# A change to a kernel

A Trainium2 kernel in raw Bass. Each change is traced through the code before it is run; then its result is given, and at the end why.

## The inputs

The reference program's inputs, by name, type and shape:

~~~text
x: float32 [8, 128, 128]
cond_8: float32 [8, 8]
L0_cond_W_base: float32 [128, 128]
L0_cond_b_base: float32 [128]
L0_cond_As: float32 [8, 16, 128]
L0_cond_Bs: float32 [8, 128, 16]
L0_ffn_router_w: float32 [8, 128]
L0_ffn_w1: float32 [8, 512, 128]
L0_ffn_b1: float32 [8, 512]
L0_ffn_w2: float32 [8, 128, 512]
L0_ffn_b2: float32 [8, 128]
L1_cond_W_up: float32 [8, 256, 128]
L1_cond_b_up: float32 [8, 256]
L1_cond_W_gate: float32 [8, 256, 128]
L1_cond_b_gate: float32 [8, 256]
L1_cond_W_down: float32 [8, 128, 256]
L1_cond_b_down: float32 [8, 128]
L1_ffn_Wg: float32 [128, 8]
L1_ffn_W1: float32 [8, 128, 512]
L1_ffn_b1: float32 [8, 512]
L1_ffn_W2: float32 [8, 512, 128]
L1_ffn_b2: float32 [8, 128]
~~~

## The kernel

This version passes the check below. Parts that the changes do not touch are left out, as marked.

~~~python
from contextlib import ExitStack
import numpy as np
import concourse.bass as bass
from concourse import mybir
P = 128
T, C = 1024, 128
NC = T // P
E = 8
R = 16
F = 512
NF = F // P
FW = F + NF
H = 256
K = 2
LORA_SCALE = 32.0 / R
RING = 4
WB_RING = 4
NB = K * T // P
NPAIR = NB + E - 1
CAP = 256
NH = CAP // P
ROW = C + E
PLANES = 6
NJ = P // E
DIGITS = [2.0 ** -(5 + 4 * s) for s in range(6)]
STEPS = len(DIGITS)
NEG = -3.0e38
F32 = mybir.dt.float32
BF16 = mybir.dt.bfloat16
I32 = mybir.dt.int32
I16 = mybir.dt.int16
U32 = mybir.dt.uint32
ALU = mybir.AluOpType
ACT = mybir.ActivationFunctionType
AX = mybir.AxisListType
_WIDTHS = [("ident", P), ("tri", P), ("iota", P), ("rev", E), ("pcol", 1), ("lt", NC * E), ("le", E),
           ("slotj", NPAIR), ("dval", K * NC), ("cval", NC), ("same", P), ("coarse", 2), ("steps", STEPS)]
_AT, _n = {}, 0
for _name, _w in _WIDTHS:
    _AT[_name] = (_n, _n + _w)
    _n += _w
CONSTS = _n
BO, RT, CR, WB, LA, BB = 0, P, P + E, P + 2 * E, 2 * P + 2 * E, 3 * P + 2 * E
FIRST = BB + 1
B2R, C2R, CNR = 0, E * C, 2 * E * C
ROWS = CNR + NC * E
WU, WG, WD, BU, BG, BD = 0, H, 2 * H, 3 * H, 3 * H + 2, 3 * H + 4
CW = 3 * H + 5
def constants():
    t = np.zeros((P, CONSTS), np.float32)
    p = np.arange(P)
    def put(name, v):
        a, b = _AT[name]
        t[:, a:b] = v
# ... lines 55 to 58 left out
    put("pcol", p[:, None])
    held = np.arange(NC * E) % E
    _n = NC * E
    a, b = _AT["lt"]
    t[:_n, a:b] = held[:, None] < held[None, :]
    a, b = _AT["le"]
    t[:_n, a:b] = held[:, None] <= np.arange(E)[None, :]
    put("slotj", P * np.arange(NPAIR)[None, :] + p[:, None])
    k, c = np.meshgrid(np.arange(K), np.arange(NC), indexing="ij")
    put("dval", (P * c + T * k).reshape(1, -1))
    put("cval", P * np.arange(NC)[None, :])
    put("same", p[:, None] // NJ == p[None, :] // NJ)
    put("coarse", (p[:, None] % NJ + 1 + NJ * np.arange(2)[None, :]) * DIGITS[0])
    put("steps", (p[:, None] % NJ + 1) * np.array(DIGITS)[None, :])
    return t
def adaln_moe(nc, xT, x, first, second, rows, w1, w2, cond_w, gate_w, v1, c1, v2, consts, out):
    with ExitStack() as ctx:
        def sb(name, shape, dt=F32):
            return ctx.enter_context(nc.sbuf_tensor(name, shape, dt))
        def sem(name):
            return ctx.enter_context(nc.semaphore(name))
        rows0 = nc.dram_tensor("rows0", (T, C), F32).ap()
        rows1 = nc.dram_tensor("rows1", (T, ROW), F32).ap()
        picked = nc.dram_tensor("picked", (K * T, C), F32).ap()
        plane = [nc.dram_tensor(f"plane{e}", (T, C), F32).ap() for e in range(PLANES)]
        bank = [ctx.enter_context(nc.psum_tensor(f"bank{i}", [P, 512], F32)) for i in range(8)]
        xT_sb = sb("xT_sb", [P, T])
        x_sb = sb("x_sb", [P, NC, C])
        first_sb = sb("first_sb", [P, FIRST])
        bT_sb = first_sb[:, BO:BO + E * R]
        rt_sb = first_sb[:, RT:RT + E]
        cr_sb = first_sb[:, CR:CR + NC]
        wb_sb = first_sb[:, WB:WB + C]
        a_sb = first_sb[:, LA:LA + C]
        bb_sb = first_sb[:, BB:BB + 1]
        b_sb = sb("b_sb", [P, C])
        w1_sb = sb("w1_sb", [P, E * FW])
        w2_sb = sb("w2_sb", [P, E * NF * C])
        b2_sb = sb("b2_sb", [P, E * C])
        cw_sb = sb("cw_sb", [P, NC, CW])
        gw_sb = sb("gw_sb", [P, P])
        v1_sb = sb("v1_sb", [P, E, F])
        c1_sb = sb("c1_sb", [P, E * NF])
        v2_sb = sb("v2_sb", [P, E, NF, C])
        c2b_sb = sb("c2b_sb", [P, E, C])
        cst = sb("cst", [P, CONSTS])
        crow_sb = sb("crow_sb", [1, NC * E])
        crow = crow_sb[:].rearrange("p (b e) -> p b e", e=E)
        def const(name):
            a, b = _AT[name]
            return cst[:, a:b]
        tri = sb("tri", [P, P], BF16)
        iota = sb("iota", [P, P], BF16)
# ... lines 112 to 114 left out
        same = sb("same", [P, P], BF16)
        cr2 = sb("cr2", [P, NC])
        m1s = sb("m1s", [P, NC, E])
        gmat = sb("gmat", [P, 2, NC, E])
        bsc = sb("bsc", [P, T])
        w_eff = sb("w_eff", [P, T])
# ... lines 121 to 135 left out
        paire = sb("paire", [P, NPAIR])
        pairm = sb("pairm", [P, NPAIR])
        exi = sb("exi", [1, NPAIR], I32)
        psel = sb("psel", [P, K, NC, E])
        posk = sb("posk", [P, K * NC], I16)
        blk = sb("blk", [P, K * NC], I16)
        loc = sb("loc", [P, K * NC], I16)
        slot1h = sb("slot1h", [P, P, K * NC], BF16)
        blk1h = sb("blk1h", [P, K * NC, NB], BF16)
        blkv = sb("blkv", [P, K * NC, 2, NB], BF16)
        idxf = sb("idxf", [P, NB])
        sidx = sb("sidx", [P, NB], I32)
        gidx = sb("gidx", [P, NB], I32)
        shifted = sb("shifted", [P, NC, E])
        expd = sb("expd", [P, NC, E])
        zsum = sb("zsum", [P, NC])
        dif2 = sb("dif2", [P, NC])
        scrap = sb("scrap", [P, 1])
        wt = sb("wt", [P, K, NC])
        den = sb("den", [P, NC])
# ... lines 156 to 163 left out
        cols0 = y0[:, 0:NC].rearrange("p c d -> p (c d)").bitcast(BF16).rearrange("p (s i) -> p s i", i=K * NC)
        cols1 = xT_sb[:].bitcast(BF16).rearrange("p (s i) -> p s i", i=K * NC)
# ... lines 166 to 204 left out
        xsT = xg[:].rearrange("p i r -> p (i r)")[:, 0:NB * P]
        xgT = sb("xgT", [P, 2, CAP])
        h1T = sb("h1T", [P, 2, NF, CAP])
        yb = sb("yb", [P, 2, NH, C])
        Y1_RING = NC // NH
        y1 = x_sb[:].rearrange("p (r h) c -> p r h c", h=NH)
        in_first, in_xT, in_const, in_second, in_w1, in_w2, in_x, in_cw = (sem(n) for n in (
            "in_first", "in_xT", "in_const", "in_second", "in_w1", "in_w2", "in_x", "in_cw"))
        in_gw, in_v, in_crow, in_b2, in_c2b = sem("in_gw"), sem("in_v"), sem("in_crow"), sem("in_b2"), sem("in_c2b")
        dve = sem("dve_steps")
        consts_ready = sem("consts_ready")
        cexp_ready = sem("cexp_ready")
        cr2_ready, m1_ready, m1s_ready, g_ready, gmat_ready, logits = (sem(n) for n in (
            "cr2_ready", "m1_ready", "m1s_ready", "g_ready", "gmat_ready", "logits"))
        bsc_ready, w_summed, w_eff_ready, cols_ready = (sem(n) for n in (
            "bsc_ready", "w_summed", "w_eff_ready", "cols_ready"))
        hlf1h_ready, hlfv_ready = sem("hlf1h_ready"), [sem("hlfv_ready_0"), sem("hlfv_ready_1")]
        blk1h_ready, blkv_ready = sem("blk1h_ready"), [sem("blkv_ready_0"), sem("blkv_ready_1")]
        projected, c_tok_ready, rows0_written = sem("projected"), sem("c_tok_ready"), sem("rows0_written")
        mask_ready, prefix, onehots, slots = (sem(n) for n in ("mask_ready", "prefix", "onehots", "slots"))
        idx_ready, exi_ready, shift_ready, exp_ready = (sem(n) for n in (
            "idx_ready", "exi_ready", "shift_ready", "exp_ready"))
        held_in, held_ready, sidx_ready, pairm_ready, y0_cleared, yt_ready = (sem(n) for n in (
            "held_in", "held_ready", "sidx_ready", "pairm_ready", "y0_cleared", "yt_ready"))
        gathered = [sem(f"gathered_{q}") for q in range(RING)]
        x_turned, xsT_ready, w1_now_ready, h_ready, hT_ready, y_ready, y_kept, scattered, xa_ready = (
            sem(n) for n in ("x_turned", "xsT_ready", "w1_now_ready", "h_ready", "hT_ready",
                             "y_ready", "y_kept", "scattered", "xa_ready"))
        PIECES = [(0, 1), (1, 4), (4, NC)]
# ... lines 234 to 247 left out
        AHEAD = 4
        GATHERS_AHEAD = 5
        block = ctx.enter_context(nc.Block())
        @block.sync
        def _(sp):
            def load(dst, src, s):
                sp.dma_start(dst, src).then_inc(s, 16)
            load(first_sb[:], first, in_first)
            load(xT_sb[:], xT, in_xT)
            load(cst[:], consts, in_const)
            load(b_sb[:], second, in_second)
            load(crow_sb[:], rows[:, CNR:CNR + NC * E], in_crow)
            load(w1_sb[:], w1, in_w1)
            W2H = 6 * NF * C
            load(w2_sb[:, 0:W2H], w2[:, 0:W2H], in_w2)
            for g in range(2):
                sp.wait_ge(c_tok_ready, g + 1)
                load(rows0.rearrange("(c p) d -> p c d", p=P)[:, 4 * g:4 * g + 4], c_tok[:, 4 * g:4 * g + 4],
                     rows0_written)
            load(w2_sb[:, W2H:], w2[:, W2H:], in_w2)
            load(b2_sb[:], rows[:, B2R:B2R + E * C].to_broadcast([P, E * C]), in_b2)
            def load_cond(b):
                e = sp.value_load(cexp[0:1, b:b + 1], min_val=0, max_val=E - 1)
                load(cw_sb[:, b], cond_w[bass.ds(e, 1)].rearrange("o p w -> (o p) w"), in_cw)
            load(gw_sb[:], gate_w, in_gw)
            load(c1_sb[:], c1, in_gw)
            sp.wait_ge(cexp_ready, 1)
            for e in range(E):
                sp.wait_ge(x_turned, 2 * e + 1)
                load_cond(e)
                sp.wait_ge(x_turned, 2 * e + 2)
                load(v1_sb[:, e], v1[:, e * F:(e + 1) * F], in_v)
                load(v2_sb[:, e].rearrange("p f c -> p (f c)"), v2[:, e * NF * C:(e + 1) * NF * C], in_v)
            load(x_sb[:], x.rearrange("(c p) d -> p c d", p=P), in_x)
            load(c2b_sb[:].rearrange("p e c -> p (e c)"), rows[:, C2R:C2R + E * C].to_broadcast([P, E * C]), in_c2b)
            sp.wait_ge(scattered, NB * 16)
            for h, (c0, c1_) in enumerate(PIECES):
                load(got[:, 0, c0:c1_], picked.rearrange("(k c p) d -> k p c d", p=P, k=K)[0, :, c0:c1_], got_in[h])
            sp.wait_ge(x1_ready, NC)
            sp.wait_ge(zero_ready, 1)
            for e in range(PLANES):
                load(plane[e].rearrange("(p r) d -> p (r d)", p=P), zero, zeroed)
            sp.wait_ge(row_ready, NC)
            sp.wait_ge(sc_ready, 2)
            load(rows1.rearrange("(c p) d -> p c d", p=P), row[:], rows1_written)
            for e in range(PLANES):
                sp.wait_ge(added[e], 16 * NH)
                load(part[e].rearrange("p (c d) -> p c d", d=C), plane[e].rearrange("(c p) d -> p c d", p=P), part_in[e])
            for g in range(2):
                sp.wait_ge(out_ready, g + 1)
                load(out.rearrange("(c p) d -> p c d", p=P)[:, 4 * g:4 * g + 4], x1[:, 4 * g:4 * g + 4], out_done)
            sp.wait_ge(out_done, 32)
        @block.gpsimd
        def _(pool):
            pool.wait_ge(idx_ready, 1)
            pool.wait_ge(rows0_written, 32)
            def rows_at(idx, i):
                return bass.IndirectOffsetOnAxis(ap=idx[:, i:i + 1].bitcast(U32), axis=0)
            def gather(b):
                if b >= RING:
                    pool.wait_ge(x_turned, b - RING + 1)
                pool.indirect_dma_start(out=xs[:, b % RING], out_offset=None, in_=rows0,
                                        in_offset=rows_at(gidx, b)).then_inc(gathered[b % RING], 16)
            def scatter(b):
                pool.wait_ge(y_kept, min(b + E, NPAIR))
                pool.indirect_dma_start(out=picked, out_offset=rows_at(sidx, b), in_=y0[:, b],
                                        in_offset=None).then_inc(scattered, 16)
            LAG = 13
            for b in range(NB):
                gather(b)
                if b == LAG:
                    pool.wait_ge(sidx_ready, 1)
                if b >= LAG:
                    scatter(b - LAG)
            for b in range(NB - LAG, NB):
                scatter(b)
            pool.wait_ge(got_in[0], 32)
            pool.memset(zero, 0.0).then_inc(zero_ready, 1)
            pool.iota(iota_t, [[1, T]], base=0, channel_multiplier=0,
                      allow_small_or_imprecise_dtypes=True).then_inc(iota_ready, 1)
            def gather1(e):
                pool.wait_ge(idx1_ready, e + 1)
                for h in range(NH):
                    i = e * NH + h
                    pool.indirect_dma_start(out=xg[:, i], out_offset=None, in_=rows1,
                                            in_offset=rows_at(idx1, i)).then_inc(gathered1[e], 16)
            def add(e):
                for h in range(NH):
                    pool.wait_ge(y1_kept, NH * e + h + 1)
                    i = e * NH + h
                    pool.indirect_dma_start(out=plane[e], out_offset=rows_at(idx1, i), in_=y1[:, e % Y1_RING, h],
                                            in_offset=None).then_inc(added[e], 16)
            pool.wait_ge(hlf1h_ready, 1)
            pool.tensor_tensor(hlfv[:, :, :, 1], hlf1h[:].rearrange("p (c e) h -> p c e h", e=E),
                               const("cval").unsqueeze(2).unsqueeze(3).to_broadcast([P, NC, E, NH]), ALU.mult).then_inc(hlfv_ready[1], 1)
            pool.wait_ge(rows1_written, 16)
            for e in range(GATHERS_AHEAD):
                gather1(e)
            pool.wait_ge(zeroed, 16 * PLANES)
            for e in range(PLANES):
                add(e)
                if e + GATHERS_AHEAD < E:
                    gather1(e + GATHERS_AHEAD)
        @block.tensor
        def _(pe):
            ident = const("ident")
            def keep_warm(out_bank, n):
                for _ in range(n):
                    pe.matmul(out_bank[:], ones[:], ones[:].unsqueeze(1).to_broadcast([P, 4, P]), start=True, stop=True)
            pe.wait_ge(consts_ready, 1)
            keep_warm(bank[7], 6)
            pe.wait_ge(in_first, 16)
            pe.matmul(bank[0][:, 0:E], bT_sb, rt_sb, start=True, stop=True).then_inc(m1_ready, 1)
            keep_warm(bank[7], 1)
            rt_all = rt_sb.unsqueeze(1).to_broadcast([P, NC, E])
            pe.matmul(bank[1][:, 0:NC * E], wb_sb, rt_all, start=True, stop=False)
            pe.wait_ge(m1s_ready, 1)
            pe.matmul(bank[1][:, 0:NC * E], a_sb, m1s[:].rearrange("p b e -> p (b e)"), start=False, stop=True)
            pe.matmul(bank[1][:, NC * E:2 * NC * E], bb_sb.to_broadcast([P, P]), rt_all, start=True, stop=True).then_inc(g_ready, 1)
            keep_warm(bank[7], 3)
            pe.wait_ge(in_xT, 16)
            pe.wait_ge(gmat_ready, 1)
            for c in range(NC):
                mm = pe.matmul(bank[4][:, E * c:E * c + E], xT_sb[:, P * c:P * c + P], gmat[:, 0, c], start=True, stop=True)
            mm.then_inc(logits, 1)
            pe.wait_ge(in_const, 16)
            for g in range(2):
                pe.matmul(bank[2 + g][:], wb_sb, ident.unsqueeze(1).to_broadcast([P, 4, P]), start=True, stop=False)
            def sum_weights(g):
                pe.wait_ge(bsc_ready, 4 * g + 4)
                pe.matmul(bank[2 + g][:], a_sb, bsc[:, 512 * g:512 * g + 512], start=False, stop=True).then_inc(w_summed, 1)
            def project(g):
                pe.wait_ge(w_eff_ready, g + 1)
                for c in range(4 * g, 4 * g + 4):
                    mm = pe.matmul(bank[5 + g][:, P * (c % 4):P * (c % 4) + P], xT_sb[:, P * c:P * c + P],
                                   w_eff[:, P * c:P * c + P], start=True, stop=True)
                mm.then_inc(projected, 1)
            def running_counts(out_ap, m, width, last=True):
                pe.matmul(out_ap[:, 0:NC * width], tri[:], m[:, 0:NC * width], start=True, stop=False)
                for d in range(1, NC):
                    pe.matmul(out_ap[:, d * width:NC * width], ones[:], m[:, 0:(NC - d) * width],
                              start=False, stop=last and d == NC - 1)
            sum_weights(0)
            sum_weights(1)
            pe.wait_ge(mask_ready, 1)
            m0 = mask[:].rearrange("p c e -> p (c e)")
            pe.matmul(bank[0][0:NC * E, 0:1], m0, ones[:, 0:1], start=True, stop=True).then_inc(held_in, 1)
            running_counts(bank[7][:, 0:NC * E], m0, E, last=False)
            pe.wait_ge(held_ready, 1)
            held_all = held[0:NC * E].to_broadcast([NC * E, P])
            pe.matmul(bank[7][:, 0:NC * E], held_all, ltle[0:NC * E, 0:NC * E], start=False, stop=True)
            pe.matmul(bank[0][:, 0:E], held_all, ltle[0:NC * E, NC * E:NC * E + E], start=True, stop=True).then_inc(prefix, 1)
            project(0)
            project(1)
            keep_warm(bank[3], 3)
            for blkv_part in blkv_ready:
                pe.wait_ge(blkv_part, 1)
            pe.wait_ge(onehots, 1)
            for i in range(K * NC):
                mm = pe.matmul(bank[1][:, 0:2 * NB], slot1h[:, :, i], blkv[:, i].rearrange("p v b -> p (v b)"),
                               start=(i == 0), stop=(i == K * NC - 1))
            mm.then_inc(slots, 1)
            keep_warm(bank[3], 24)
            def turn_x(b):
                pe.wait_ge(gathered[b % RING], 16 * (b // RING) + 16)
                if b >= 2:
                    pe.wait_ge(xsT_ready, b - 1)
                pe.transpose(bank[b % 2][:, 0:P], xs[:, b % RING], ident).then_inc(x_turned, 1)
            expert = {}
            def load_expert(j):
                expert[j] = pe.value_load(exi[0:1, j:j + 1], min_val=max(0, j - NB + 1), max_val=min(j, E - 1))
            def up(j):
                pe.wait_ge(w1_now_ready, j + 1)
                pe.wait_ge(xsT_ready, min(j, NB - 1) + 1)
                if j >= 2:
                    pe.wait_ge(hT_ready, j - 1)
                e = expert[j]
                for f in range(NF):
                    mm = pe.matmul(bank[2 + j % 2][:, P * f:P * f + P], w1_now[:, j % WB_RING, P * f:P * f + P],
                                   xsT[:, bass.ds((j - e) * P, P)], start=True, stop=True)
                mm.then_inc(h_ready, 1)
            def down0(j):
                e = expert[j]
                pe.wait_ge(hT_ready, j + 1)
                if j >= 2:
                    pe.wait_ge(yt_ready, j - 1)
                for f in range(NF):
                    mm = pe.matmul(bank[6 + j % 2][:, 0:C], hT[:, j % 2, P * f:P * f + P],
                                   w2_sb[:, bass.ds(e * (NF * C) + f * C, C)], start=(f == 0), stop=(f == NF - 1))
                mm.then_inc(y_ready, 1)
            pe.wait_ge(exi_ready, 1)
            load_expert(0)
            for j in range(NPAIR + 2):
                if j < NB:
                    turn_x(j)
                if 0 <= j - 1 < NPAIR:
                    up(j - 1)
                    if j < NPAIR:
                        load_expert(j)
                if j == 2:
                    pe.wait_ge(in_w2, 32)
                if 0 <= j - 2 < NPAIR:
                    down0(j - 2)
            keep_warm(bank[0], 26)
            pe.wait_ge(in_cw, 16 * NC)
            def turn_x1(b):
                pe.wait_ge(x1_ready, b + 1)
                if b >= 1:
                    pe.wait_ge(x1T_ready, b)
                pe.transpose(bank[0][:, 0:P], x1[:, b], ident).then_inc(x1_turned, 1)
            def up_gate(b):
                pe.wait_ge(x1T_ready, b + 1)
                if b >= 2:
                    pe.wait_ge(hid_ready, b - 1)
                for m in range(4):
                    mm = pe.matmul(bank[2 + b % 2][:, P * m:P * m + P], cw_sb[:, b, P * m:P * m + P], x1T[:, b % 2],
                                   start=True, stop=True)
                mm.then_inc(upgate, 1)
            def down1(b):
                pe.wait_ge(hid_ready, b + 1)
                if b >= 2:
                    pe.wait_ge(dT_ready, b - 1)
                for h in range(2):
                    mm = pe.matmul(bank[4 + b % 2][:, 0:P], cw_sb[:, b, WD + P * h:WD + P * h + P],
                                   hid[:, b % 2, h], start=(h == 0), stop=(h == 1))
                mm.then_inc(down, 1)
            def turn_d(b):
                pe.wait_ge(dT_ready, b + 1)
                if b >= 1:
                    pe.wait_ge(row_ready, b)
                pe.transpose(bank[6][:, 0:P], dT[:, P * b:P * b + P], ident).then_inc(d_turned, 1)
                if b >= 2:
                    pe.wait_ge(tanh_ready, b - 1)
                pe.matmul(bank[(7, 1)[b % 2]][:, 0:P], gw_sb[:], dT[:, P * b:P * b + P],
                          start=True, stop=True).then_inc(logits1, 1)
            pe.wait_ge(in_gw, 32)
            for b in range(NC + 3):
# ... lines 485 to 514 left out
            def find_slots(e):
                pe.wait_ge(onehot1, e + 1)
                if e:
                    pe.wait_ge(idx1_ready, e)
                for c in range(NC):
                    mm = pe.matmul(bank[1][:, 0:2 * NH], one1[:, e % 2, :, c],
                                   hlfv[:, c, e].rearrange("p v h -> p (v h)"), start=(c == 0), stop=(c == NC - 1))
                mm.then_inc(slots1, 1)
            def turn_xg(e):
                pe.wait_ge(gathered1[e], 16 * NH)
                if e >= 1:
                    pe.wait_ge(xgT_ready, e)
                for h in range(NH):
                    mm = pe.transpose(bank[0][:, P * h:P * h + P], xg[:, e * NH + h, 0:C], ident)
                mm.then_inc(xg_turned, 1)
            def up1(e, h):
                pe.wait_ge(xgT_ready, e + 1)
                u = 2 * e + h
                if u >= 3:
                    pe.wait_ge(h1T_ready, 2 * (u - 3) + 2)
                for f in range(2):
                    fc = 2 * h + f
                    mm = pe.matmul(bank[2 + u % 3][:, CAP * f:CAP * f + CAP], v1_sb[:, e, P * fc:P * fc + P],
                                   xgT[:, e % 2], start=True, stop=True)
                mm.then_inc(h1_ready, 1)
            def down_e(e):
                pe.wait_ge(h1T_ready, 4 * (e + 1))
                for h in range(NH):
                    if e >= 1:
                        pe.wait_ge(y1_ready, NH * (e - 1) + h + 1)
                    for f in range(NF):
                        mm = pe.matmul(bank[6 + h][:, 0:C], h1T[:, e % 2, f, P * h:P * h + P],
                                       v2_sb[:, e, f], start=(f == 0), stop=(f == NF - 1))
                    mm.then_inc(y1_sent, 1)
            def spread_out(e):
                for h in range(NH):
                    n = (e - PLANES) * NH + h
                    pe.wait_ge(spread_ready, n + 1)
                    pe.wait_ge(y1_kept, NH * e + h + 1)
                    for c in range(NC):
                        mm = pe.matmul(bank[(1, 5)[c // 4]][:, P * (c % 4):P * (c % 4) + P], spread1h[n][:, P * c:P * c + P],
                                       y1[:, e % Y1_RING, h], start=(n == 0 and c % 4 == 0), stop=(n == (E - PLANES) * NH - 1 and c % 4 == 3))
                        if n == (E - PLANES) * NH - 1 and c % 4 == 3:
                            mm.then_inc(summed, 1)
            pe.wait_ge(in_v, 16 * 2 * E)
            keep_warm(bank[7], 6)
# ... lines 561 to 583 left out
                if e > PLANES:
                    spread_out(e - 1)
            down_e(E - 1)
            spread_out(E - 1)
        @block.scalar
        def _(act):
            act.wait_ge(in_second, 16)
            act.wait_ge(cr2_ready, 1)
            for c in range(NC):
                act.activation(bsc[:, C * c:C * c + C], b_sb[:], ACT.Identity, scale=cr2[:, c:c + 1]).then_inc(bsc_ready, 1)
            act.wait_ge(in_const, 16)
            act.activation(cols0, const("iota").unsqueeze(2).to_broadcast([P, P, K * NC]), ACT.Copy).then_inc(cols_ready, 1)
            for g in range(2):
                act.wait_ge(w_summed, g + 1)
                act.activation(w_eff[:, 512 * g:512 * g + 512], bank[2 + g][:], ACT.Copy).then_inc(w_eff_ready, 1)
            for g in range(2):
                act.wait_ge(projected, g + 1)
                act.activation(c_tok[:, 4 * g:4 * g + 4].rearrange("p c d -> p (c d)"), bank[5 + g][:], ACT.Copy).then_inc(c_tok_ready, 1)
            act.wait_ge(blk1h_ready, 1)
            act.activation(blkv[:, :, 0], blk1h[:], ACT.Identity, scale=const("pcol")).then_inc(blkv_ready[0], 1)
            act.wait_ge(shift_ready, 1)
            act.activation(expd[:], shifted[:], ACT.Exp).then_inc(exp_ready, 1)
            act.activation(den[:], dif2[:], ACT.Exp).then_inc(exp_ready, 1)
            act.activation(scrap[:], bb_sb, ACT.Silu)
            act.activation(cols1, const("iota").unsqueeze(2).to_broadcast([P, P, K * NC]), ACT.Copy).then_inc(cols_ready, 1)
            def take_x(b):
                act.wait_ge(x_turned, b + 1)
                act.activation(xsT[:, P * b:P * b + P], bank[b % 2][:, 0:P], ACT.Identity, bias=bb_sb).then_inc(xsT_ready, 1)
            def take_h(j):
                act.wait_ge(h_ready, j + 1)
                if j >= 2:
                    act.wait_ge(y_ready, j - 1)
                for f in range(NF):
                    ins = act.activation(hT[:, j % 2, P * f:P * f + P], bank[2 + j % 2][:, P * f:P * f + P], ACT.Relu,
                                         bias=w1_now[:, j % WB_RING, F + f:F + f + 1])
                ins.then_inc(hT_ready, 1)
            for j in range(NPAIR + 1):
                if j < NB:
                    take_x(j)
                if 0 <= j - 1 < NPAIR:
                    take_h(j - 1)
            act.wait_ge(scattered, NB * 16)
            for h, (c0, c1_) in enumerate(PIECES):
                act.dma_start(got[:, 1, c0:c1_], picked.rearrange("(k c p) d -> k p c d", p=P, k=K)[1, :, c0:c1_]).then_inc(got_in[h], 16)
            def take_x1(b):
                act.wait_ge(x1_turned, b + 1)
                if b >= 2:
                    act.wait_ge(upgate, b - 1)
                act.activation(x1T[:, b % 2], bank[0][:, 0:P], ACT.Copy).then_inc(x1T_ready, 1)
            def silu(b):
                act.wait_ge(upgate, b + 1)
                if b >= 2:
                    act.wait_ge(hid_ready, b - 1)
                for h in range(2):
                    ins = act.activation(su[:, b % 2, h], bank[2 + b % 2][:, P * h:P * h + P], ACT.Silu,
                                         bias=cw_sb[:, b, BU + h:BU + h + 1])
                ins.then_inc(silu_ready, 1)
            def take_d(b):
                act.wait_ge(down, b + 1)
                act.activation(dT[:, P * b:P * b + P], bank[4 + b % 2][:, 0:P], ACT.Identity,
                               bias=cw_sb[:, b, BD:BD + 1]).then_inc(dT_ready, 1)
            def take_row(b):
                act.wait_ge(d_turned, b + 1)
                act.activation(row[:, b, 0:C], bank[6][:, 0:P], ACT.Copy).then_inc(row_ready, 1)
            def squash(b):
                act.wait_ge(logits1, b + 1)
                act.activation(th[:, P * b:P * b + P], bank[(7, 1)[b % 2]][:, 0:P], ACT.Tanh, scale=0.5).then_inc(tanh_ready, 1)
            for b in range(NC + 3):
                if b < NC:
# ... lines 653 to 669 left out
            def take_xg(e):
                act.wait_ge(xg_turned, e + 1)
                if e >= 2:
                    act.wait_ge(h1_ready, 2 * (e - 1))
                act.activation(xgT[:, e % 2], bank[0][:, 0:CAP], ACT.Copy).then_inc(xgT_ready, 1)
            def gelu(e, h):
                if e >= 2:
                    act.wait_ge(y1_sent, NH * (e - 1))
                act.wait_ge(h1_ready, 2 * e + h + 1)
                for f in range(2):
                    fc = 2 * h + f
                    act.activation(h1T[:, e % 2, fc], bank[2 + (2 * e + h) % 3][:, CAP * f:CAP * f + CAP],
                                   ACT.Gelu, bias=c1_sb[:, e * NF + fc:e * NF + fc + 1]).then_inc(h1T_ready, 1)
# ... lines 683 to 695 left out
        def _(v):
            done = [0]
            def link(ins):
                done[0] = done[0] + 1
                ins.then_inc(dve, 1)
                v.wait_ge(dve, done[0])
            def bc(ap, dim, n):
                return ap.unsqueeze(dim).to_broadcast([*ap.shape[:dim], n, *ap.shape[dim:]])
            def int_sum(out_ap, in_ap):
                with nc.allow_low_precision(reason="integers, exact in float32"):
                    return v.tensor_reduce(out_ap, in_ap, AX.X, ALU.add)
            v.memset(ones[:], 1.0).then_inc(consts_ready, 1)
            v.wait_ge(in_first, 16)
            v.tensor_scalar(cr2[:], cr_sb, LORA_SCALE, None, ALU.mult).then_inc(cr2_ready, 1)
            v.wait_ge(cr2_ready, 1)
            v.wait_ge(m1_ready, 1)
            v.tensor_tensor(m1s[:], bc(bank[0][:, 0:E], 1, NC), bc(cr2[:], 2, E), ALU.mult).then_inc(m1s_ready, 1)
            v.wait_ge(g_ready, 1)
            v.tensor_copy(gmat[:].rearrange("p v b e -> p (v b e)"), bank[1][:, 0:2 * NC * E]).then_inc(gmat_ready, 1)
            v.wait_ge(in_const, 16)
            v.tensor_copy(tri[:], const("tri"))
            v.tensor_copy(same[:], const("same"))
            v.memset(tau[:], 0.0)
            v.tensor_copy(iota[:], const("iota"))
# ... lines 720 to 736 left out
            v.tensor_tensor(dif2[:], top[:, 1], top[:, 0], ALU.subtract)
            v.tensor_tensor(shifted[:], lg[:], bc(top[:, 0], 2, E), ALU.subtract).then_inc(shift_ready, 1)
            v.wait_ge(prefix, 1)
            pos = bank[7][:, 0:NC * E].rearrange("p (c e) -> p c e", e=E)
            link(v.tensor_tensor(psel[:], sel[:], bc(pos, 1, K), ALU.mult))
            link(int_sum(posk[:], psel[:].rearrange("p k c e -> p (k c) e")))
            v.tensor_scalar(blk[:], posk[:], 7, None, ALU.logical_shift_right)
            link(v.tensor_scalar(loc[:], posk[:], P - 1, None, ALU.bitwise_and))
            v.tensor_tensor(blk1h[:], bc(iota[:, 0:NB], 1, K * NC), bc(blk[:], 2, NB), ALU.is_equal).then_inc(blk1h_ready, 1)
            v.wait_ge(blk1h_ready, 1)
            v.tensor_tensor(blkv[:, :, 1], blk1h[:], bc(const("dval"), 2, NB), ALU.mult).then_inc(blkv_ready[1], 1)
            v.wait_ge(cols_ready, 1)
            v.tensor_tensor(slot1h[:], cols0, bc(loc[:], 1, P), ALU.is_equal).then_inc(onehots, 1)
            link(v.tensor_copy(cinc[:], bank[0][:, 0:E]))
            link(v.tensor_scalar(cl[:], cinc[:], float(K * T - 1), None, ALU.min))
            link(v.tensor_scalar(cb[:], cl[:], 7, None, ALU.logical_shift_right))
            link(v.tensor_tensor(passed[:], cb[:], const("iota")[:, 0:E], ALU.add))
            link(v.tensor_tensor(pairc[:], bc(passed[:], 1, NPAIR), bc(const("iota")[:, 0:NPAIR], 2, E), ALU.is_lt))
            link(v.tensor_reduce(pairx[:], pairc[:], AX.X, ALU.add))
            v.tensor_copy(exi[:], pairx[0:1]).then_inc(exi_ready, 1)
            v.wait_ge(slots, 1)
            link(v.tensor_reduce(idxf[:], bank[1][:, 0:2 * NB].rearrange("p (v b) -> p b v", v=2), AX.X, ALU.add))
            v.tensor_copy(sidx[:], idxf[:]).then_inc(sidx_ready, 1)
            v.wait_ge(sidx_ready, 1)
            v.tensor_scalar(gidx[:], sidx[:], T - 1, None, ALU.bitwise_and).then_inc(idx_ready, 1)
            expert = {}
            def load_expert(j):
                expert[j] = v.value_load(exi[0:1, j:j + 1], min_val=max(0, j - NB + 1), max_val=min(j, E - 1))
            def take_w1(j):
                e = expert[j]
                if j >= WB_RING:
                    v.wait_ge(hT_ready, j - WB_RING + 1)
                v.tensor_copy(w1_now[:, j % WB_RING], w1_sb[:, bass.ds(e * FW, FW)]).then_inc(w1_now_ready, 1)
            v.wait_ge(exi_ready, 1)
# ... lines 771 to 774 left out
            load_expert(WB_RING - 1)
            v.memset(y0[:, 0:NB], 0.0).then_inc(y0_cleared, 1)
            link(v.scalar_tensor_tensor(pairs_[:], pairx[:], float(-P), const("slotj"), ALU.mult, ALU.add))
            link(v.tensor_tensor(pairc[:], bc(cinc[:], 1, NPAIR), bc(pairs_[:], 2, E), ALU.is_le))
            link(v.tensor_reduce(paire[:], pairc[:], AX.X, ALU.add))
            v.tensor_tensor(pairm[:], paire[:], pairx[:], ALU.is_equal).then_inc(pairm_ready, 1)
            v.wait_ge(in_crow, 16)
            link(v.tensor_reduce(cmax[:], crow, AX.X, ALU.max))
            link(v.tensor_tensor(carg[:], crow, bc(cmax[:], 2, E), ALU.is_equal))
            link(v.tensor_tensor(carg[:], carg[:], bc(const("rev")[0:1], 1, NC), ALU.mult))
            link(v.tensor_reduce(cmax[:], carg[:], AX.X, ALU.max))
            v.tensor_scalar(cexp[:], cmax[:], -1.0, float(E), ALU.mult, ALU.add).then_inc(cexp_ready, 1)
            def keep(j):
                e = expert[j]
                v.wait_ge(y_ready, j + 1)
                v.tensor_tensor(yt[:, j % 2], bank[6 + j % 2][:, 0:C], b2_sb[:, bass.ds(e * C, C)],
                                ALU.add).then_inc(yt_ready, 1)
                v.wait_ge(yt_ready, j + 1)
                if j:
                    v.wait_ge(y_kept, j)
                at_b = y0[:, bass.ds(j - e, 1)].rearrange("p o c -> p (o c)")
                v.scalar_tensor_tensor(at_b, yt[:, j % 2], pairm[:, j:j + 1], at_b, ALU.mult, ALU.add).then_inc(y_kept, 1)
            v.wait_ge(in_b2, 16)
            v.wait_ge(y0_cleared, 1)
# ... lines 799 to 813 left out
            def add_first(c):
                for h, (c0, c1_) in enumerate(PIECES):
                    if c == c0:
                        v.wait_ge(got_in[h], 32)
                v.scalar_tensor_tensor(xa[:, c], got[:, 0, c], wt[:, 0, c:c + 1], x_sb[:, c], ALU.mult, ALU.add).then_inc(xa_ready, 1)
            def add_second(c):
                v.wait_ge(xa_ready, c + 1)
                v.scalar_tensor_tensor(x1[:, c], got[:, 1, c], wt[:, 1, c:c + 1], xa[:, c], ALU.mult, ALU.add).then_inc(x1_ready, 1)
            def gate_up(b):
                v.wait_ge(silu_ready, b + 1)
                if b >= 2:
                    v.wait_ge(down, b - 1)
                for h in range(2):
                    ins = v.scalar_tensor_tensor(hid[:, b % 2, h], bank[2 + b % 2][:, P * (2 + h):P * (3 + h)],
                                                 cw_sb[:, b, BG + h:BG + h + 1], su[:, b % 2, h], ALU.add, ALU.mult)
                ins.then_inc(hid_ready, 1)
            def score_batch(b):
                v.wait_ge(tanh_ready, b + 1)
                now = scT[:, P * b:P * b + P]
                v.tensor_scalar(now, th[:, P * b:P * b + P], 1.0, 0.5, ALU.add, ALU.mult).then_inc(scT_ready, 1)
                v.wait_ge(scT_ready, b + 1)
                for i in range(2):
                    v.tensor_scalar(reached[:, P * i:P * i + P], now, const("coarse")[:, i:i + 1], None, ALU.is_ge, ALU.add,
                                    accum_out=coarse_n[:, i, b:b + 1]).then_inc(dve, 1)
                done[0] += 2
                if b == NC - 1:
                    v.wait_ge(dve, done[0])
# ... lines 841 to 850 left out
                    add_second(c)
                gate_up(b)
                if b >= 3:
                    score_batch(b - 3)
            for b in range(NC - 3, NC):
                score_batch(b)
            steps = const("steps")
            link(v.tensor_reduce(coarse_sum[:], coarse_n[:], AX.X, ALU.add))
            v.tensor_scalar(coarse_enough[:], coarse_sum[:], float(CAP), None, ALU.is_ge).then_inc(enough_ready, 1)
            v.wait_ge(cols_ready, 2)
            for s in range(STEPS):
                if s:
                    link(v.tensor_scalar(reached, scT, thr[:], None, ALU.is_ge, ALU.add, accum_out=count[:]))
                    v.tensor_scalar(enough[:], count[:], float(CAP), None, ALU.is_ge).then_inc(enough_ready, 1)
                early = s + 2 < STEPS
                if early:
                    link(v.tensor_tensor(ahead[:], tau[:], steps[:, s + 1:s + 2], ALU.add))
                v.wait_ge(counted, s + 1)
                if early:
# ... lines 870 to 893 left out
            link(v.tensor_scalar(loc1[:].rearrange("p e c -> p c e"), posi[:].rearrange("p (c e) -> p c e", e=E), P - 1, None,
                                 ALU.bitwise_and))
            v.tensor_tensor(hlf1h[:], bc(iota[:, 0:NH], 1, NC * E), bc(half[:], 2, NH), ALU.is_equal).then_inc(hlf1h_ready, 1)
            def place(e):
                if e >= 2:
                    v.wait_ge(slots1, e - 1)
                v.tensor_tensor(one1[:, e % 2], cols1[:, :, 0:NC], bc(loc1[:, e], 1, P),
                                ALU.is_equal).then_inc(onehot1, 1)
            def index(e):
                v.wait_ge(slots1, e + 1)
                int_sum(idx1[:, NH * e:NH * e + NH],
                        bank[1][:, 0:2 * NH].rearrange("p (v h) -> p h v", v=2)).then_inc(idx1_ready, 1)
            def spread_rows():
                v.wait_ge(idx1_ready, E)
                v.wait_ge(iota_ready, 1)
                link(v.tensor_copy(idx1f[:], idx1[:, PLANES * NH:E * NH]))
                for n in range((E - PLANES) * NH):
                    v.tensor_scalar(spread1h[n], iota_t, idx1f[:, n:n + 1], None, ALU.is_equal).then_inc(spread_ready, 1)
            def score(e, h):
                v.wait_ge(y1_sent, NH * e + h + 1)
                if Y1_RING <= e:
                    v.wait_ge(added[e - Y1_RING], 16 * NH)
                v.tensor_tensor(yb[:, e % 2, h], bank[6 + h][:, 0:C], c2b_sb[:, e], ALU.add).then_inc(y1_ready, 1)
                v.wait_ge(y1_ready, NH * e + h + 1)
                v.tensor_scalar(y1[:, e % Y1_RING, h], yb[:, e % 2, h], xg[:, e * NH + h, C + e:C + e + 1], None,
                                ALU.mult).then_inc(y1_kept, 1)
            acc = x1[:].rearrange("p c d -> p (c d)")
            def take_part(e):
                v.wait_ge(part_in[e], 16)
                link(v.tensor_tensor(acc, acc, part[e], ALU.add))
# ... lines 924 to 943 left out
def kernel(x, cond_8, L0_cond_W_base, L0_cond_b_base, L0_cond_As, L0_cond_Bs, L0_ffn_router_w, L0_ffn_w1,
# ... lines 945 to 955 left out
        a(L1_cond_b_up).reshape(E, 2, P).transpose(0, 2, 1), a(L1_cond_b_gate).reshape(E, 2, P).transpose(0, 2, 1),
        a(L1_cond_b_down).reshape(E, P, 1)], axis=2)
    laid_out = {
        "xT": xf.T,
        "x": xf,
        "first": np.concatenate([
            a(L0_cond_Bs).transpose(1, 0, 2).reshape(C, E * R), a(L0_ffn_router_w).T,
            np.repeat(a(cond_8).T, R, axis=0), a(L0_cond_W_base), a(L0_cond_As).reshape(E * R, C),
            a(L0_cond_b_base).reshape(C, 1)], axis=1),
        "second": a(L0_cond_Bs).transpose(0, 2, 1).reshape(E * R, C),
        "w1": np.concatenate([a(L0_ffn_w1).transpose(2, 0, 1), a(L0_ffn_b1).reshape(E, NF, P).transpose(2, 0, 1)],
                             axis=2).reshape(P, E * FW),
        "rows": np.concatenate([a(L0_ffn_b2).reshape(1, E * C), a(L1_ffn_b2).reshape(1, E * C),
                                a(cond_8).reshape(1, NC * E)], axis=1),
        "w2": a(L0_ffn_w2).transpose(2, 0, 1).reshape(NF, P, E, C).transpose(1, 2, 0, 3).reshape(P, E * NF * C),
        "cond_w": cond_w,
        "gate_w": np.repeat(a(L1_ffn_Wg), NJ, axis=1),
        "v1": a(L1_ffn_W1).transpose(1, 0, 2).reshape(C, E * F),
        "c1": a(L1_ffn_b1).reshape(E, NF, P).transpose(2, 0, 1).reshape(P, E * NF),
# ... lines 975 to 979 left out
    for name in ("xT", "x", "first", "second", "rows", "w1", "w2", "cond_w", "gate_w", "v1", "c1", "v2", "consts"):
# ... lines 981 to 983 left out
        args.append(nc.dram_tensor(f"in_{name}", v.shape, mybir.dt.from_np(v.dtype), kind="ExternalInput").ap())
    args.append(nc.dram_tensor("out_x", (T, C), F32, kind="ExternalOutput").ap())
# ... lines 986 to 989 left out
~~~

## The check

Each version is built for the chip and then run in the instruction-level simulator with its race detector on. The run must end, and the outputs must be finite and agree with the reference within bounds. A version can fail by a data race, a semaphore race, a deadlock, NaN or inf, wrong values, a read of memory that it has not written, or a refusal by the build. The simulator fills memory that was never written with NaN and refuses most reads of bytes that still belong to an earlier tile.

## Change 1, to the kernel above

~~~diff
--- before.py
+++ after.py
@@ -34,7 +34,7 @@
 ACT = mybir.ActivationFunctionType
 AX = mybir.AxisListType
 _WIDTHS = [("ident", P), ("tri", P), ("iota", P), ("rev", E), ("pcol", 1), ("lt", NC * E), ("le", E),
-           ("slotj", NPAIR), ("dval", K * NC), ("cval", NC), ("same", P), ("coarse", 2), ("steps", STEPS)]
+           ("slotj", NPAIR), ("dval", 2 * K * NC), ("cval", NC), ("same", P), ("coarse", 2), ("steps", STEPS)]
 _AT, _n = {}, 0
 for _name, _w in _WIDTHS:
     _AT[_name] = (_n, _n + _w)
@@ -65,7 +65,7 @@
     t[:_n, a:b] = held[:, None] <= np.arange(E)[None, :]
     put("slotj", P * np.arange(NPAIR)[None, :] + p[:, None])
     k, c = np.meshgrid(np.arange(K), np.arange(NC), indexing="ij")
-    put("dval", (P * c + T * k).reshape(1, -1))
+    put("dval", np.stack([P * c, T * k], axis=2).reshape(1, -1))
     put("cval", P * np.arange(NC)[None, :])
     put("same", p[:, None] // NJ == p[None, :] // NJ)
     put("coarse", (p[:, None] % NJ + 1 + NJ * np.arange(2)[None, :]) * DIGITS[0])
@@ -91,7 +91,8 @@
         wb_sb = first_sb[:, WB:WB + C]
         a_sb = first_sb[:, LA:LA + C]
         bb_sb = first_sb[:, BB:BB + 1]
-        b_sb = sb("b_sb", [P, C])
+        second_sb = sb("second_sb", [P, 2 * C])
+        b_sb, wbT_sb = second_sb[:, 0:C], second_sb[:, C:2 * C]
         w1_sb = sb("w1_sb", [P, E * FW])
         w2_sb = sb("w2_sb", [P, E * NF * C])
         b2_sb = sb("b2_sb", [P, E * C])
@@ -142,8 +143,7 @@
         loc = sb("loc", [P, K * NC], I16)
         slot1h = sb("slot1h", [P, P, K * NC], BF16)
         blk1h = sb("blk1h", [P, K * NC, NB], BF16)
-        blkv = sb("blkv", [P, K * NC, 2, NB], BF16)
-        idxf = sb("idxf", [P, NB])
+        blkv = sb("blkv", [P, K * NC, 3, NB], BF16)
         sidx = sb("sidx", [P, NB], I32)
         gidx = sb("gidx", [P, NB], I32)
         shifted = sb("shifted", [P, NC, E])
@@ -211,6 +211,8 @@
         in_first, in_xT, in_const, in_second, in_w1, in_w2, in_x, in_cw = (sem(n) for n in (
             "in_first", "in_xT", "in_const", "in_second", "in_w1", "in_w2", "in_x", "in_cw"))
         in_gw, in_v, in_crow, in_b2, in_c2b = sem("in_gw"), sem("in_v"), sem("in_crow"), sem("in_b2"), sem("in_c2b")
+        cols1_ready = sem("cols1_ready")
+        in_w2_first = sem("in_w2_first")
         dve = sem("dve_steps")
         consts_ready = sem("consts_ready")
         cexp_ready = sem("cexp_ready")
@@ -255,11 +257,11 @@
             load(first_sb[:], first, in_first)
             load(xT_sb[:], xT, in_xT)
             load(cst[:], consts, in_const)
-            load(b_sb[:], second, in_second)
+            load(second_sb[:], second, in_second)
             load(crow_sb[:], rows[:, CNR:CNR + NC * E], in_crow)
             load(w1_sb[:], w1, in_w1)
-            W2H = 6 * NF * C
-            load(w2_sb[:, 0:W2H], w2[:, 0:W2H], in_w2)
+            W2H = 3 * NF * C
+            load(w2_sb[:, 0:W2H], w2[:, 0:W2H], in_w2_first)
             for g in range(2):
                 sp.wait_ge(c_tok_ready, g + 1)
                 load(rows0.rearrange("(c p) d -> p c d", p=P)[:, 4 * g:4 * g + 4], c_tok[:, 4 * g:4 * g + 4],
@@ -299,6 +301,12 @@
             sp.wait_ge(out_done, 32)
         @block.gpsimd
         def _(pool):
+            pool.wait_ge(in_const, 16)
+            pool.tensor_copy(cols0, const("iota").unsqueeze(2).to_broadcast([P, P, K * NC])).then_inc(cols_ready, 1)
+            pool.wait_ge(blk1h_ready, 1)
+            pool.tensor_tensor(blkv[:, :, 1:3], blk1h[:].unsqueeze(2).to_broadcast([P, K * NC, 2, NB]),
+                               const("dval").rearrange("p (i v) -> p i v", v=2).unsqueeze(3).to_broadcast([P, K * NC, 2, NB]),
+                               ALU.mult).then_inc(blkv_ready[1], 1)
             pool.wait_ge(idx_ready, 1)
             pool.wait_ge(rows0_written, 32)
             def rows_at(idx, i):
@@ -370,17 +378,18 @@
             for c in range(NC):
                 mm = pe.matmul(bank[4][:, E * c:E * c + E], xT_sb[:, P * c:P * c + P], gmat[:, 0, c], start=True, stop=True)
             mm.then_inc(logits, 1)
-            pe.wait_ge(in_const, 16)
-            for g in range(2):
-                pe.matmul(bank[2 + g][:], wb_sb, ident.unsqueeze(1).to_broadcast([P, 4, P]), start=True, stop=False)
+            pe.wait_ge(in_second, 16)
+            for c in range(NC):
+                pe.matmul(bank[5 + c // 4][:, P * (c % 4):P * (c % 4) + P], xT_sb[:, P * c:P * c + P], wbT_sb,
+                          start=(c % 4 == 0), stop=False)
             def sum_weights(g):
                 pe.wait_ge(bsc_ready, 4 * g + 4)
-                pe.matmul(bank[2 + g][:], a_sb, bsc[:, 512 * g:512 * g + 512], start=False, stop=True).then_inc(w_summed, 1)
+                pe.matmul(bank[2 + g][:], a_sb, bsc[:, 512 * g:512 * g + 512], start=True, stop=True).then_inc(w_summed, 1)
             def project(g):
                 pe.wait_ge(w_eff_ready, g + 1)
                 for c in range(4 * g, 4 * g + 4):
                     mm = pe.matmul(bank[5 + g][:, P * (c % 4):P * (c % 4) + P], xT_sb[:, P * c:P * c + P],
-                                   w_eff[:, P * c:P * c + P], start=True, stop=True)
+                                   w_eff[:, P * c:P * c + P], start=False, stop=(c % 4 == 3))
                 mm.then_inc(projected, 1)
             def running_counts(out_ap, m, width, last=True):
                 pe.matmul(out_ap[:, 0:NC * width], tri[:], m[:, 0:NC * width], start=True, stop=False)
@@ -389,6 +398,7 @@
                               start=False, stop=last and d == NC - 1)
             sum_weights(0)
             sum_weights(1)
+            pe.wait_ge(in_const, 16)
             pe.wait_ge(mask_ready, 1)
             m0 = mask[:].rearrange("p c e -> p (c e)")
             pe.matmul(bank[0][0:NC * E, 0:1], m0, ones[:, 0:1], start=True, stop=True).then_inc(held_in, 1)
@@ -402,12 +412,12 @@
             keep_warm(bank[3], 3)
             for blkv_part in blkv_ready:
                 pe.wait_ge(blkv_part, 1)
-            pe.wait_ge(onehots, 1)
             for i in range(K * NC):
-                mm = pe.matmul(bank[1][:, 0:2 * NB], slot1h[:, :, i], blkv[:, i].rearrange("p v b -> p (v b)"),
+                pe.wait_ge(onehots, i // NC + 1)
+                mm = pe.matmul(bank[4][:, 0:3 * NB], slot1h[:, :, i], blkv[:, i].rearrange("p v b -> p (v b)"),
                                start=(i == 0), stop=(i == K * NC - 1))
             mm.then_inc(slots, 1)
-            keep_warm(bank[3], 24)
+            keep_warm(bank[3], 14)
             def turn_x(b):
                 pe.wait_ge(gathered[b % RING], 16 * (b // RING) + 16)
                 if b >= 2:
@@ -445,7 +455,9 @@
                     if j < NPAIR:
                         load_expert(j)
                 if j == 2:
-                    pe.wait_ge(in_w2, 32)
+                    pe.wait_ge(in_w2_first, 16)
+                if j == 5:
+                    pe.wait_ge(in_w2, 16)
                 if 0 <= j - 2 < NPAIR:
                     down0(j - 2)
             keep_warm(bank[0], 26)
@@ -590,9 +602,8 @@
             act.wait_ge(in_second, 16)
             act.wait_ge(cr2_ready, 1)
             for c in range(NC):
-                act.activation(bsc[:, C * c:C * c + C], b_sb[:], ACT.Identity, scale=cr2[:, c:c + 1]).then_inc(bsc_ready, 1)
+                act.activation(bsc[:, C * c:C * c + C], b_sb, ACT.Identity, scale=cr2[:, c:c + 1]).then_inc(bsc_ready, 1)
             act.wait_ge(in_const, 16)
-            act.activation(cols0, const("iota").unsqueeze(2).to_broadcast([P, P, K * NC]), ACT.Copy).then_inc(cols_ready, 1)
             for g in range(2):
                 act.wait_ge(w_summed, g + 1)
                 act.activation(w_eff[:, 512 * g:512 * g + 512], bank[2 + g][:], ACT.Copy).then_inc(w_eff_ready, 1)
@@ -605,7 +616,7 @@
             act.activation(expd[:], shifted[:], ACT.Exp).then_inc(exp_ready, 1)
             act.activation(den[:], dif2[:], ACT.Exp).then_inc(exp_ready, 1)
             act.activation(scrap[:], bb_sb, ACT.Silu)
-            act.activation(cols1, const("iota").unsqueeze(2).to_broadcast([P, P, K * NC]), ACT.Copy).then_inc(cols_ready, 1)
+            act.activation(cols1, const("iota").unsqueeze(2).to_broadcast([P, P, K * NC]), ACT.Copy).then_inc(cols1_ready, 1)
             def take_x(b):
                 act.wait_ge(x_turned, b + 1)
                 act.activation(xsT[:, P * b:P * b + P], bank[b % 2][:, 0:P], ACT.Identity, bias=bb_sb).then_inc(xsT_ready, 1)
@@ -743,22 +754,21 @@
             v.tensor_scalar(blk[:], posk[:], 7, None, ALU.logical_shift_right)
             link(v.tensor_scalar(loc[:], posk[:], P - 1, None, ALU.bitwise_and))
             v.tensor_tensor(blk1h[:], bc(iota[:, 0:NB], 1, K * NC), bc(blk[:], 2, NB), ALU.is_equal).then_inc(blk1h_ready, 1)
-            v.wait_ge(blk1h_ready, 1)
-            v.tensor_tensor(blkv[:, :, 1], blk1h[:], bc(const("dval"), 2, NB), ALU.mult).then_inc(blkv_ready[1], 1)
             v.wait_ge(cols_ready, 1)
-            v.tensor_tensor(slot1h[:], cols0, bc(loc[:], 1, P), ALU.is_equal).then_inc(onehots, 1)
+            for k in range(K):
+                v.tensor_tensor(slot1h[:, :, NC * k:NC * k + NC], cols0[:, :, NC * k:NC * k + NC],
+                                bc(loc[:, NC * k:NC * k + NC], 1, P), ALU.is_equal).then_inc(onehots, 1)
             link(v.tensor_copy(cinc[:], bank[0][:, 0:E]))
             link(v.tensor_scalar(cl[:], cinc[:], float(K * T - 1), None, ALU.min))
             link(v.tensor_scalar(cb[:], cl[:], 7, None, ALU.logical_shift_right))
             link(v.tensor_tensor(passed[:], cb[:], const("iota")[:, 0:E], ALU.add))
+            v.wait_ge(slots, 1)
+            int_sum(gidx[:], bank[4][:, 0:2 * NB].rearrange("p (v b) -> p b v", v=2)).then_inc(idx_ready, 1)
             link(v.tensor_tensor(pairc[:], bc(passed[:], 1, NPAIR), bc(const("iota")[:, 0:NPAIR], 2, E), ALU.is_lt))
             link(v.tensor_reduce(pairx[:], pairc[:], AX.X, ALU.add))
             v.tensor_copy(exi[:], pairx[0:1]).then_inc(exi_ready, 1)
-            v.wait_ge(slots, 1)
-            link(v.tensor_reduce(idxf[:], bank[1][:, 0:2 * NB].rearrange("p (v b) -> p b v", v=2), AX.X, ALU.add))
-            v.tensor_copy(sidx[:], idxf[:]).then_inc(sidx_ready, 1)
-            v.wait_ge(sidx_ready, 1)
-            v.tensor_scalar(gidx[:], sidx[:], T - 1, None, ALU.bitwise_and).then_inc(idx_ready, 1)
+            v.wait_ge(idx_ready, 1)
+            v.tensor_tensor(sidx[:], gidx[:], bank[4][:, 2 * NB:3 * NB], ALU.add).then_inc(sidx_ready, 1)
             expert = {}
             def load_expert(j):
                 expert[j] = v.value_load(exi[0:1, j:j + 1], min_val=max(0, j - NB + 1), max_val=min(j, E - 1))
@@ -857,7 +867,7 @@
             steps = const("steps")
             link(v.tensor_reduce(coarse_sum[:], coarse_n[:], AX.X, ALU.add))
             v.tensor_scalar(coarse_enough[:], coarse_sum[:], float(CAP), None, ALU.is_ge).then_inc(enough_ready, 1)
-            v.wait_ge(cols_ready, 2)
+            v.wait_ge(cols1_ready, 1)
             for s in range(STEPS):
                 if s:
                     link(v.tensor_scalar(reached, scT, thr[:], None, ALU.is_ge, ALU.add, accum_out=count[:]))
@@ -962,7 +972,7 @@
             a(L0_cond_Bs).transpose(1, 0, 2).reshape(C, E * R), a(L0_ffn_router_w).T,
             np.repeat(a(cond_8).T, R, axis=0), a(L0_cond_W_base), a(L0_cond_As).reshape(E * R, C),
             a(L0_cond_b_base).reshape(C, 1)], axis=1),
-        "second": a(L0_cond_Bs).transpose(0, 2, 1).reshape(E * R, C),
+        "second": np.concatenate([a(L0_cond_Bs).transpose(0, 2, 1).reshape(E * R, C), a(L0_cond_W_base).T], axis=1),
         "w1": np.concatenate([a(L0_ffn_w1).transpose(2, 0, 1), a(L0_ffn_b1).reshape(E, NF, P).transpose(2, 0, 1)],
                              axis=2).reshape(P, E * FW),
         "rows": np.concatenate([a(L0_ffn_b2).reshape(1, E * C), a(L1_ffn_b2).reshape(1, E * C),
~~~

### Trace

**Step 1. Inventory, in diff order.**
- `dval` widens from 16 to 32 columns and holds (P*c, T*k) pairs.
- `second_sb` [P, 256] replaces `b_sb`, with views `b_sb` and `wbT_sb`.
- `blkv` goes to 3 planes and `idxf` goes.
- New semaphores are `cols1_ready` and `in_w2_first`.
- SP: `second_sb` load; W2H becomes 3 experts, its first part counted on `in_w2_first`.
- Pool: `cols0` copy and a product into `blkv[:, :, 1:3]`.
- PE: base projection goes to banks 5 and 6, `sum_weights` starts its bank, `project` accumulates, the `in_const` wait moves, slots go to bank 4 with `onehots` at 1 and 2, warm count is 14, and w2 waits are split.
- ACT: `cols0` leaves, `cols1` counts on `cols1_ready`.
- DVE: `dval` product leaves, slot1h in halves, `gidx` summed directly, `sidx` added afterwards.
- Host: `second` gains W_base.T.

**Step 2. Constants.** `np.stack([P * c, T * k], axis=2)` has shape (2, 8, 2), flattened to 32. Entry 2i is 128c and entry 2i+1 is 1024k for i = 8k+c. The width is 2*2*8 = 32, and later offsets follow from `_AT`. For i = 15 the pair is 896, 1024; both are exact in bf16. `rearrange("p (i v) -> p i v", v=2)` matches that order.

**Step 3. Second load.** The host array is 128 by 128 beside 128 by 128, so 128 by 256, equal to `second_sb`. ACT and PE both wait `in_second` 16 before reading. In the old form `wb_sb.T @ ident` gave W_base.T, with input channels on partitions; `wbT_sb` holds that very matrix. SBUF grows by 512 bytes here and 512 in `blkv`, with `dval` +64 and `idxf` -64: about 1 KiB. The full total cannot be formed, as allocations are left out.

**Step 4. Does the split accumulation keep its sums?** For c = 0, `start=(c % 4 == 0)` clears the written bits of bank 5 and writes columns 0:128. c = 1, 2, 3 have start False on columns whose bits are clear, so they overwrite and set. c = 4 does the same for bank 6. The Trainium skill's PSUM page states that `first_mm` clears the whole bank over the written quadrants, and that a later matmul overwrites where a bit is clear and adds where it is set. The outputs span all 128 partitions, so all quadrants are covered.

Between these and `project`, PE writes banks 2, 3, 0 and 7 only. No start falls in 5 or 6. `project(0)` then adds onto set bits for c = 0..3, giving x W_base.T + x (A.T bsc). Result: base plus low-rank part, as before. ACT reads bank 5 after `projected` 1, while PE writes bank 6.

**Step 5. Banks 2 and 3.** `sum_weights` now has start=True and is the only matmul in its group, so `w_eff` is the low-rank part. `project(g)` waits `w_eff_ready` g+1, and `keep_warm(bank[3], 3)` follows `project(1)`, hence follows ACT's read of bank 3.

**Step 6. Moved `in_const` wait.** The removed matmuls were the early readers of `ident`. Its next printed reader is `turn_x`, well after the moved wait. `tri` and `ltle` are SBUF copies; the former is written by DVE, the latter's writer is left out but is not changed.

**Step 7. Pool additions.** `cols0` is y0's first 4096 bytes, 2048 bf16 = 128*16. Pool waits `in_const` 16, copies integers up to 127 and increments `cols_ready`. DVE waits `cols_ready` 1 before reading; y0's memset is later on DVE, after `slots`. All operands are SBUF, so Pool may touch them.

The product has shape [P, 16, 2, 16] for all three operands. `blk1h` needs strides 16, 0, 1: three free dims, which the three 3-D patterns of a tensor_tensor hold. Pool waits `blk1h_ready` 1. It writes planes 1 and 2, ACT plane 0: disjoint bytes. `blkv_ready[1]` has one incrementer, and PE waits both. DVE's deleted wait on `blk1h_ready` guarded only the deleted product.

**Step 8. slot1h halves.** k = 0 writes columns 0:8 and raises `onehots` to 1; k = 1 writes 8:16 and raises it to 2. PE at i = 0 and 7 waits 1; at i = 8 and 15 waits 2. Does PE read i = 0 while DVE writes the other half? The elements interleave but no byte is shared. Both increments come from one FIFO engine, so value 1 means the first half.

**Step 9. Is bank 4 free for slots?** Logits lay in columns 0:64, and slots write 0:48. The logits' first readers are left out, as is the definition of `lg`. The last printed use, `shifted`, precedes the `link` on psel, then blk1h. PE waits on `blkv_ready`, each of which follows `blk1h_ready`, so DVE has passed that read. The next printed writer of bank 4 is `down1`, behind the whole first layer, which needs `sidx`. No printed line reads old logits later.

The i = 0 matmul starts the group and i = 15 ends it.

**Step 10. Index arithmetic.** Columns 0:16 hold p, 16:32 hold 128c, 32:48 hold 1024k. `int_sum` over v = 2 gives p + 128c, the old `sidx & 1023`. It sits under the low-precision allowance and writes I32, as `posk` writes I16. `sidx` waits `idx_ready` 1, then adds 1024k: one PSUM input only, so legal. Example p = 5, c = 7, k = 1: gidx 901, sidx 1925. Pool reads `gidx` after `idx_ready`, and `sidx` after `sidx_ready` at b = 13. The removed `idxf` has no printed reader left.

**Step 11. Can the moved `slots` wait cycle?** DVE needs slots; PE needs `held_ready` (its writer left out, unchanged), `w_eff_ready`, both blkv parts and onehots. DVE raises onehots before waiting. ACT reaches its blkv write after `projected` 2, which PE issues earlier; Pool needs only `in_const` and `blk1h_ready`. `exi` comes after slots, and PE needs `exi_ready` only after slots. There is no cycle.

**Step 12. Split w2.** The first load holds experts 0..2. `down0(0)` to `down0(2)` run at j = 2..4 with only `in_w2_first`. pairx[j] counts experts with cb+e < j, so at most j: the experts are at most 0, 1, 2. The `value_load` bound `min(j, E - 1)` agrees. Pair 3 runs at j = 5, after `in_w2` 16, whose single load lands the rest. Each semaphore now counts one DMA.

**Step 13. cols1.** ACT overwrites xT_sb after waiting `projected` 2; the new base matmuls read xT_sb earlier on PE, and matmuls complete in program order. DVE waits `cols1_ready` 1, the only count it gets.

**Step 14. Weighing.** No printed line yields a fault. The riskiest access is the slots group overwriting the logits in bank 4, closed by the `blkv_ready` waits behind `blk1h_ready`; next is the early w2 read, closed by pairx[j] ≤ j. What stays open is left-out uses of `lg` and the SBUF total. The forecast is a pass.

Verdict before the run: it passes the check (chance of passing: 88 in 100).

### Result

The version passed the check. It also gave the right result on a Trainium2 chip.

## Why change 1 passed

A near version failed with a data race:

~~~text
PsumBankConflict: PSUM bank conflict (core 0): PE WRITE(bank1) and the earlier DVE READ(bank1) both use PSUM bank 1, partitions 0-31, and nothing orders them: the earlier instruction is DVE instruction #41 and engine PE is only synchronized with DVE instructions through #40.
Prior Instruction I-2876 : DVE TensorTensor wait:S[idx_ready]>=1 out=[dt.int32@sidx_set:[[16, 128], [1, 16]]] in=[dt.int32@gidx_set:[[16, 128], [1, 16]], dt.float32@bank1_set+32:[[512, 128], [1, 16]]] op=AluOpType.add  update:S[sidx_ready]++1
[cut]
~~~

From that version to this one:

~~~diff
--- before.py
+++ after.py
@@ -415,5 +415,5 @@
             for i in range(K * NC):
                 pe.wait_ge(onehots, i // NC + 1)
-                mm = pe.matmul(bank[1][:, 0:3 * NB], slot1h[:, :, i], blkv[:, i].rearrange("p v b -> p (v b)"),
+                mm = pe.matmul(bank[4][:, 0:3 * NB], slot1h[:, :, i], blkv[:, i].rearrange("p v b -> p (v b)"),
                                start=(i == 0), stop=(i == K * NC - 1))
             mm.then_inc(slots, 1)
@@ -764,10 +764,10 @@
             link(v.tensor_tensor(passed[:], cb[:], const("iota")[:, 0:E], ALU.add))
             v.wait_ge(slots, 1)
-            int_sum(gidx[:], bank[1][:, 0:2 * NB].rearrange("p (v b) -> p b v", v=2)).then_inc(idx_ready, 1)
+            int_sum(gidx[:], bank[4][:, 0:2 * NB].rearrange("p (v b) -> p b v", v=2)).then_inc(idx_ready, 1)
             link(v.tensor_tensor(pairc[:], bc(passed[:], 1, NPAIR), bc(const("iota")[:, 0:NPAIR], 2, E), ALU.is_lt))
             link(v.tensor_reduce(pairx[:], pairc[:], AX.X, ALU.add))
             v.tensor_copy(exi[:], pairx[0:1]).then_inc(exi_ready, 1)
             v.wait_ge(idx_ready, 1)
-            v.tensor_tensor(sidx[:], gidx[:], bank[1][:, 2 * NB:3 * NB], ALU.add).then_inc(sidx_ready, 1)
+            v.tensor_tensor(sidx[:], gidx[:], bank[4][:, 2 * NB:3 * NB], ALU.add).then_inc(sidx_ready, 1)
             expert = {}
             def load_expert(j):
~~~

The change splits the index read in two. `gidx` is summed first and raises `idx_ready`; `sidx` reads the slots bank again, with three instructions in between. Of these two reads Pool's gathers up to b = 13 wait only for the first, through `idx_ready`, so PE can start the first layer while that second read is pending.

The near version kept slots in bank 1. Its message names DVE's `sidx` add, "DVE instruction #41", as the unordered earlier read, with PE synchronized through #40. Instruction #40 is likely the `exi` copy, which PE waits for with `pe.wait_ge(exi_ready, 1)`. The PE writer is likely `turn_x(1)`, into `bank[b % 2]`; it waits only for `gathered[1]`, before `up(0)` waits for any `w1_now_ready`.

Here both reads use `bank[4]`. Its next printed PE writer is `down1(0)`, behind `pe.wait_ge(hid_ready, b + 1)`, raised by DVE's `gate_up`, which DVE issues long after the `sidx` add. In the version before the change, `link` completed the only read of the slots in bank 1 before `idx_ready`.

The deciding rule is the message's: a PSUM bank used by two engines in the same partition quadrant needs an order. The Trainium skill's PSUM page agrees: two engines on one bank and quadrant at once raise `PSUM_COLLISION`. The near version on a chip: not run.

The trace in hindsight. The forecast was right. Step 9 decided it: "The next printed writer of bank 4 is `down1`, behind the whole first layer, which needs `sidx`." Recounted: logits take 64 columns and slots 48; 5 + 896 = 901, plus 1024 is 1925; SBUF grows by 1024 bytes net.

Step 14 ranked the overwritten logits first, while the near run shows that the late `sidx` read was the closer risk; no step asked what bank 1 would have done.

Left-out lines carried the readers of the logits and `lg` (step 9), the writer of `held_ready` (step 11), `ltle` (step 6) and the SBUF total (step 3). The pass settles these for the simulator and build, and the chip run gave the right result.

To carry over. When a semaphore is raised after the first of two PSUM reads, find the next writer of that bank on another engine and check that its waits also cover the second read.
